# A change to a kernel

A Trainium2 kernel in Tile for eight cores. Each change is traced through the code before it is run; then its result is given, and at the end why.

## The inputs

From the reference program:

~~~python
kernel_name = 'mk_conv_seq_d2_conv_nchw64_1021e3'
~~~

The reference program's inputs, by name, type and shape, before any split over the cores:

~~~text
x: bfloat16 [16, 64, 64, 64]
L0_conv_conv_w1: bfloat16 [64, 64, 3, 3]
L0_conv_conv_b1: bfloat16 [64]
L0_conv_conv_w2: bfloat16 [64, 64, 3, 3]
L0_conv_conv_b2: bfloat16 [64]
L0_conv_in_proj_w: bfloat16 [64, 256]
L0_conv_conv1d_w: bfloat16 [128, 1, 4]
L0_conv_conv1d_b: bfloat16 [128]
L0_conv_x_proj_w: bfloat16 [128, 36]
L0_conv_dt_proj_w: bfloat16 [4, 128]
L0_conv_dt_proj_b: bfloat16 [128]
L0_conv_A_log: bfloat16 [128, 16]
L0_conv_D: bfloat16 [128]
L0_conv_out_proj_w: bfloat16 [128, 64]
L1_conv_w_cam: bfloat16 [64, 64]
L1_conv_w_q: bfloat16 [32, 64]
L1_conv_w_k: bfloat16 [32, 64]
L1_conv_w_v: bfloat16 [64, 64]
L1_conv_w_bn: bfloat16 [64, 128]
~~~

## The kernel

This version passes the check below.

~~~python
import concourse.bass as bass
import concourse.tile as tile
from concourse import mybir
from concourse.masks import make_identity
F32 = mybir.dt.float32
BF = mybir.dt.bfloat16
AF = mybir.ActivationFunctionType
ALU = mybir.AluOpType
AX = mybir.AxisListType
T = 1024
NCH = 4
NS = 16
def input_shard_spec():
    return {"x": (("core_a", "core_b", "hbm"), None, None, None)}
def kernel(tc, ins, outs):
    nc = tc.nc
    out = outs[0]
    with tc.sbuf_pool(name="sb", bufs=1) as sb, tc.psum_pool(name="ps", bufs=1) as ps:
        K(tc, nc, ins, out, sb, ps).run()
class Im:
    pass
class K:
    def __init__(self, tc, nc, ins, out, sb, ps):
        self.tc, self.nc, self.ins, self.out, self.sb, self.ps = tc, nc, ins, out, sb, ps
        self.pw = {k[8:]: v for k, v in ins.items() if k.startswith("L0_conv_")}
        self.aw = {k[8:]: v for k, v in ins.items() if k.startswith("L1_conv_")}
        self.n = 0
    def t(self, shape, dt, tag, bufs=1):
        self.n += 1
        return self.sb.tile(shape, dt, name=f"{tag}_{self.n}", tag=tag, bufs=bufs)
    def big(self):
        self.n += 1
        return self.ps.tile([128, 1024], F32, name=f"big_{self.n}", tag="big", bufs=2)
    def yb(self):
        self.n += 1
        return self.ps.tile([128, 1024], F32, name=f"y_{self.n}", tag="y", bufs=1)
    def mm(self, shape=(128, 512), dt=F32):
        self.n += 1
        return self.ps.tile(list(shape), dt, name=f"m_{self.n}", tag="m", bufs=2)
    av = mm
    def act(self, *a, **k):
        return self.tc.keep_in_program_order(self.nc.scalar.activation(*a, **k))
    def later(self, d, f):
        self.misc.setdefault(self.hs + d, []).append(f)
    def run_misc(self):
        urgent, self.urgent = self.urgent, []
        for f in urgent + self.misc.pop(self.hs, []):
            f()
    def run(self):
        self.misc, self.hs = {}, 0
        self.queue, self.urgent = [], []
        self.t_dve = self.t_act = 0.0
        self.weights()
        self.conv_alloc()
        self.conv1(0)
        self.conv1(1)
        self.conv2(0)
        self.rest_weights()
        im = [self.setup_image(0), None]
        self.pre(im[0], [0])
        self.conv1(2)
        self.conv2(1)
        steps = [(i, c, k) for i in range(2) for c in range(NCH) for k in range(NS // 2)]
        N = len(steps)
        def image1():
            im[1] = self.setup_image(1)
        at = lambda st, f: self.misc.setdefault(2 * st, []).append(f)
        at(1, lambda: self.conv1(3))
        at(2, lambda: self.conv2(2))
        at(3, lambda: self.conv2(3))
        at(4, lambda: self.pre(im[0], [1, 2, 3]))
        at(7, lambda: (image1(), self.pre(im[1], [0, 1])))
        at(9, lambda: self.pre(im[1], [2, 3]))
        self.S = {}
        for s in range(-3, N + 2):
            if s + 3 < N:
                i, c, k = steps[s + 3]
                self.loads(s + 3, im[i], c, k)
            if 0 <= s + 2 < N:
                self.da(s + 2)
            if 0 <= s + 1 < N:
                self.dbu(s + 1)
            for m in range(2):
                if s >= 0:
                    self.hs = 2 * s + m
                    self.run_misc()
                    if s < N:
                        self.scan1(s, m)
                    self.fill(2.6, 1.04)
            if 0 <= s < N:
                self.hc(s)
            if 2 <= s <= N + 1:
                self.sums(s - 2)
                i, c, k = steps[s - 2]
                if k == NS // 2 - 1:
                    self.later(1, lambda i=i, c=c: self.post(im[i], c))
        while self.misc or self.queue or self.urgent:
            self.hs += 1
            self.run_misc()
            for _ in range(3):
                if self.queue:
                    self.queue.pop(0)()
        self.send(im[0])
        self.send(im[1])
    def fill(self, dve, act):
        self.t_dve += dve
        self.t_act += act
        while self.queue and self.t_act + 0.9 <= self.t_dve:
            self.queue.pop(0)()
            self.t_act += 0.9
        if not self.queue:
            self.t_act = max(self.t_act, self.t_dve)
    def weights(self):
        nc, t, pw, aw = self.nc, self.t, self.pw, self.aw
        self.xin = t([128, 64, 64], BF, "vT", 2)
        xf = self.ins["x"].rearrange("b c h w -> (b c) h w")
        for r in range(4):
            nc.sync.dma_start(out=self.xin[:, 16 * r:16 * r + 16, :], in_=xf[:, 16 * r:16 * r + 16, :])
        idf = t([128, 128], F32, "idf")
        make_identity(nc, idf[:])
        idb = t([128, 128], BF, "idb")
        nc.vector.tensor_copy(idb[:], idf[:])
        self.idf, self.idb = idf, idb
        self.cw, self.cb, self.cbs = [], [], []
        for k in (1, 2):
            wb = t([128, 128, 9], BF, "h", 4)
            nc.gpsimd.memset(wb[:], 0.0)
            for im in range(2):
                nc.scalar.dma_start(
                    out=wb[64 * im:64 * im + 64, 64 * im:64 * im + 64, :].rearrange("p a b -> p (a b)"),
                    in_=pw[f"conv_w{k}"].rearrange("o i a b -> o (i a b)"))
            wt = t([128, 9, 128], BF, f"cwt{k}")
            for h in range(2):
                n0, n1 = (0, 4) if h == 0 else (4, 9)
                p = self.ps.tile([128, 8, 128], BF, name=f"cwp{k}{h}", tag="m", bufs=2)
                n1 = min(n1, n0 + 8)
                for j in range(n0, n1):
                    nc.tensor.transpose(p[:, j - n0, :], wb[:, :, j], idb[:])
                nc.vector.tensor_copy(wt[:, n0:n1, :], p[:, 0:n1 - n0, :])
            b0 = t([128, 1], BF, f"cb{k}b")
            for im in range(2):
                nc.scalar.dma_start(out=b0[64 * im:64 * im + 64, :], in_=pw[f"conv_b{k}"][:].unsqueeze(1))
            b1 = t([128, 1], F32, f"cb{k}f")
            nc.vector.tensor_copy(b1[:], b0[:])
            b2 = t([128, 1], F32, f"cb{k}s")
            nc.vector.tensor_scalar(b2[:], b1[:], 0.01, None, ALU.mult)
            self.cbs.append(b2)
            self.cw.append(wt)
            self.cb.append(b1)
    def rest_weights(self):
        nc, t, pw, aw = self.nc, self.t, self.pw, self.aw
        idf, idb = self.idf, self.idb
        win = t([128, 256], BF, "win")
        for im in range(2):
            nc.sync.dma_start(out=win[64 * im:64 * im + 64, :], in_=pw["in_proj_w"][:, :])
        self.win = win
        c1 = t([128, 128, 4], BF, "c1")
        nc.sync.dma_start(out=c1[:].rearrange("p d j -> p (d j)"),
                            in_=pw["conv1d_w"].rearrange("d a j -> (d a j)").unsqueeze(0).broadcast_to([128, 512]))
        wj = t([128, 4, 128], BF, "wj")
        for j in range(4):
            nc.vector.tensor_tensor(wj[:, j, :], win[:, 0:128], c1[:, :, j], ALU.mult)
        self.wj = wj
        def vec(name, key):
            b0 = t([128, 1], BF, name + "b")
            nc.sync.dma_start(out=b0[:], in_=pw[key][:].unsqueeze(1))
            b1 = t([128, 1], F32, name + "f")
            nc.vector.tensor_copy(b1[:], b0[:])
            return b1
        self.c1b = vec("c1bias", "conv1d_b")
        self.dtb = vec("dtbias", "dt_proj_b")
        Dv = vec("Dv", "D")
        self.diagD = t([128, 128], BF, "diagD")
        nc.vector.tensor_scalar(self.diagD[:], idf[:], Dv[:], None, ALU.mult)
        xp = t([128, 36], BF, "xp")
        nc.sync.dma_start(out=xp[:], in_=pw["x_proj_w"][:, :])
        self.xp = xp
        dtw = t([4, 128], BF, "dtw")
        nc.sync.dma_start(out=dtw[:], in_=pw["dt_proj_w"][:, :])
        p = self.mm((4, 128), BF)
        nc.tensor.transpose(p[:], xp[:, 0:4], idb[:])
        xpT = t([4, 128], BF, "xpT")
        nc.vector.tensor_copy(xpT[:], p[:])
        p = self.mm((128, 128))
        nc.tensor.matmul(p[:], xpT[:], dtw[:], start=True, stop=True)
        self.wdt = t([128, 128], BF, "wdt")
        nc.vector.tensor_copy(self.wdt[:], p[:])
        al = t([128, NS], BF, "al")
        alv = pw["A_log"].rearrange("(g d) n -> n d g", d=8)
        for n in range(NS):
            nc.sync.dma_start(out=al[8 * n:8 * n + 8, :], in_=alv[n])
        i8 = t([128, 8], F32, "i8")
        nc.vector.tensor_reduce(i8[:], idf[:].rearrange("p (n d) -> p d n", d=8), axis=AX.X, op=ALU.add)
        self.sel = t([128, 4, 32], BF, "sel")
        nc.vector.memset(self.sel[:], 0.0)
        for r in range(4):
            nc.vector.tensor_copy(self.sel[:, r, 8 * r:8 * r + 8], i8[:])
        alf = t([128, NS], F32, "alf")
        nc.vector.tensor_scalar(alf[:], al[:], 85.0, None, ALU.min)
        ae = t([128, NS], F32, "ae")
        self.act(ae[:], alf[:], AF.Exp)
        self.A = t([128, NS], F32, "A")
        nc.vector.tensor_scalar(self.A[:], ae[:], -1.0, None, ALU.mult)
        self.wo = t([128, 2, 64], BF, "wo")
        for im in range(2):
            nc.sync.dma_start(out=self.wo[:, im, :], in_=pw["out_proj_w"][:, :])
        wq = t([32, 64], BF, "wq")
        nc.sync.dma_start(out=wq[:], in_=aw["w_q"][:, :])
        wk = t([32, 64], BF, "wk")
        nc.sync.dma_start(out=wk[:], in_=aw["w_k"][:, :])
        p = self.mm((64, 64))
        nc.tensor.matmul(p[:], wq[:], wk[:], start=True, stop=True)
        self.gT = t([64, 2, 64], BF, "gT")
        nc.vector.tensor_copy(self.gT[:, 0, :], p[:])
        nc.vector.tensor_copy(self.gT[:, 1, :], p[:])
        ga = t([64, 64], F32, "gabs")
        g1 = t([64, 1], F32, "g1")
        self.act(ga[:], p[:], AF.Abs, accum_out=g1[:])
        p = self.mm((64, 64))
        nc.tensor.transpose(p[:], ga[:], idf[0:64, 0:64])
        g2 = t([64, 1], F32, "g2")
        nc.vector.tensor_reduce(g2[:], p[:], axis=AX.X, op=ALU.add)
        g3 = t([64, 1], F32, "g3")
        nc.vector.tensor_scalar(g3[:], g1[:], g2[:], 0.5, ALU.add, ALU.mult)
        self.gb = t([64, 128], F32, "gb")
        nc.vector.tensor_copy(self.gb[:], g3[:].to_broadcast([64, 128]))
        wc = t([64, 64], BF, "wc")
        nc.sync.dma_start(out=wc[:], in_=aw["w_cam"][:, :])
        self.wvc = t([64, 128], BF, "wvc")
        p = self.mm((64, 64), BF)
        nc.tensor.transpose(p[:], wc[:], idb[0:64, 0:64])
        nc.vector.tensor_copy(self.wvc[:, 64:128], p[:])
        wbn = t([64, 128], BF, "wbn")
        nc.sync.dma_start(out=wbn[:], in_=aw["w_bn"][:, :])
        p = self.mm((128, 64), BF)
        nc.tensor.transpose(p[:], wbn[:], idb[0:64, 0:64])
        self.wbnT = t([128, 64], BF, "wbnT")
        nc.vector.tensor_copy(self.wbnT[:], p[:])
        wv = t([128, 64], BF, "wv")
        nc.sync.dma_start(out=wv[64:128, :], in_=aw["w_v"][:, :])
        p = self.mm((64, 64))
        nc.tensor.matmul(p[:], wv[64:128, :], self.wbnT[64:128, :], start=True, stop=True)
        nc.vector.tensor_copy(self.wvc[:, 0:64], p[:])
    def conv_alloc(self):
        self.y1 = self.t([128, 64, 64], BF, "vT", 2)
        self.y2 = self.t([128, 64, 64], BF, "xk", 2)
    def conv1(self, blk):
        self.conv(self.xin, self.y1, 0, blk)
    def conv2(self, blk):
        self.conv(self.y1, self.y2, 1, blk)
    def conv(self, src, dst, k, blk):
        nc, t = self.nc, self.t
        taps = [(1, 1)] + [(a, b) for a in range(3) for b in range(3) if (a, b) != (1, 1)]
        p = self.big()
        for half in range(2):
            r0 = blk * 16 + half * 8
            po = p[:, 512 * half:512 * half + 512].rearrange("p (r w) -> p r w", w=64)
            for q, (dy, dx) in enumerate(taps):
                lo = max(r0, 1 - dy)
                hi = min(r0 + 8, 65 - dy)
                wl, wh = max(0, 1 - dx), min(64, 65 - dx)
                nc.tensor.matmul(
                    po[:, lo - r0:hi - r0, wl:wh], self.cw[k][:, dy * 3 + dx, :],
                    src[:, lo + dy - 1:hi + dy - 1, wl + dx - 1:wh + dx - 1],
                    start=(q == 0), stop=(q == 8))
        lo_ = t([128, T], F32, "da", 6)
        self.act(lo_[:], p[:], AF.Identity, bias=self.cbs[k][:], scale=0.01)
        nc.vector.scalar_tensor_tensor(dst[:, blk * 16:blk * 16 + 16, :].rearrange("p r w -> p (r w)"), p[:],
                                       self.cb[k][:], lo_[:], ALU.add, ALU.max)
    def setup_image(self, i):
        t = self.t
        im = Im()
        im.i = i
        im.u, im.zs, im.dr, im.acc = {}, {}, {}, {}
        im.xk = None
        im.carry = t([128, NS], BF, "carry", 2)
        im.xm = im.res = None
        return im
    def pre(self, im, chunks):
        nc, t = self.nc, self.t
        i = im.i
        y = self.y2[64 * i:64 * i + 64].rearrange("p r w -> p (r w)")
        pt = slice(64 * i, 64 * i + 64)
        H = (slice(0, 512), slice(512, 1024))
        us = {}
        drs = {}
        def store(name, c, src, rows):
            d = nc.dram_tensor(f"{name}_{i}_{c}", [rows, T], BF)
            nc.sync.dma_start(out=d[:, :], in_=src[:])
            im.dr[c][name] = d
        for c in chunks:
            im.dr[c] = {}
            us[c] = t([128, T], BF, "u", 3)
            p = self.big()
            for q in range(2):
                s0 = c * T + 512 * q
                for n, j in enumerate((3, 2, 1, 0)):
                    sh = 3 - j
                    lo = max(s0, sh)
                    nc.tensor.matmul(p[:, 512 * q + lo - s0:512 * q + 512], self.wj[pt, j, :],
                                     y[:, lo - sh:s0 + 512 - sh], start=(n == 0), stop=(n == 3))
            self.act(us[c][:], p[:], AF.Silu, bias=self.c1b[:])
        for c in chunks:
            z = t([128, T], BF, "zs", 2)
            p = self.big()
            for q in range(2):
                s0 = c * T + 512 * q
                nc.tensor.matmul(p[:, H[q]], self.win[pt, 128:256], y[:, s0:s0 + 512], start=True, stop=True)
            self.act(z[:], p[:], AF.Silu)
            store("zs", c, z, 128)
        for n, c in enumerate(chunks):
            u = us[c]
            store("u", c, u, 128)
            de = t([128, T], BF, "de", 2)
            p = self.big()
            for q in range(2):
                nc.tensor.matmul(p[:, H[q]], self.wdt[:], u[:, H[q]], start=True, stop=True)
            self.act(de[:], p[:], AF.Softplus, bias=self.dtb[:])
            store("de", c, de, 128)
            bcs = t([32, T], BF, "bcs", 2)
            p = self.big()
            for q in range(2):
                nc.tensor.matmul(p[0:32, H[q]], self.xp[:, 4:36], u[:, H[q]], start=True, stop=True)
            self.act(bcs[:], p[0:32, :], AF.Copy)
            store("bc", c, bcs, 32)
            def rest(c=c, u=u, de=de):
                du = t([128, T], BF, "du", 2)
                eng = nc.vector if c == 0 and i == 0 else nc.gpsimd
                eng.tensor_tensor(du[:], de[:], u[:], ALU.mult)
                store("du", c, du, 128)
            if i == 0 and c == 0:
                rest()
            else:
                rest()
        self.t_act += 3.9 * len(chunks) + 3.9
    def loads(self, s, im, c, k):
        nc, t = self.nc, self.t
        o = Im()
        self.S[s] = o
        o.im, o.c, o.k = im, c, k
        dr = im.dr[c]
        de, du, bc = dr["de"], dr["du"], dr["bc"]
        if k == 0:
            im.br = t([128, T], BF, "br", 2)
            im.cr = t([128, T], BF, "cr", 2)
            nc.sync.dma_start(out=im.br[:], in_=bc[0:16, :].unsqueeze(1).broadcast_to([16, 8, T]))
            nc.sync.dma_start(out=im.cr[:], in_=bc[16:32, :].unsqueeze(1).broadcast_to([16, 8, T]))
        if k == 2:
            im.u[c] = t([128, T], BF, "ul", 2)
            nc.sync.dma_start(out=im.u[c][:], in_=dr["u"][:, :])
            im.zs[c] = t([128, T], BF, "zl", 2)
            nc.sync.dma_start(out=im.zs[c][:], in_=dr["zs"][:, :])
        o.br, o.cr = im.br, im.cr
        dev = de[:, :].rearrange("(j r d) t -> r d j t", r=4, d=8)
        duv = du[:, :].rearrange("(j r d) t -> r d j t", r=4, d=8)
        r, jj = k // 2, k % 2
        o.dl = t([128, 2, T], BF, "dl", 3)
        o.db = t([128, 2, T], BF, "db", 4)
        for tile_, view in ((o.dl, dev), (o.db, duv)):
            for m in range(2):
                nc.sync.dma_start(out=tile_[:, m, :],
                                  in_=view[r][:, 2 * jj + m, :].unsqueeze(0).broadcast_to([16, 8, T]))
    def dbu(self, s):
        o = self.S[s]
        eng = self.nc.gpsimd if s % 4 == 3 else self.nc.vector
        eng.tensor_tensor(o.db[:], o.db[:], o.br[:].unsqueeze(1).to_broadcast([128, 2, T]), ALU.mult)
    def da(self, s):
        o = self.S[s]
        o.da = []
        for m in range(2):
            g = 4 * (2 * (o.k % 2) + m) + o.k // 2
            d = self.t([128, T], F32, "da", 6)
            self.act(d[:], o.dl[:, m, :], AF.Exp, scale=self.A[:, g:g + 1])
            o.da.append(d)
    def scan1(self, s, m):
        nc = self.nc
        o = self.S[s]
        if m == 0:
            o.h = self.t([128, 2, T], BF, "h", 4)
        n = 2 * o.k + m
        init = 0.0 if o.c == 0 else o.im.carry[:, n:n + 1]
        nc.vector.tensor_tensor_scan(o.h[:, m, :], o.da[m][:], o.db[:, m, :], init, ALU.mult, ALU.add)
    def hc(self, s):
        nc = self.nc
        o = self.S[s]
        if o.c < NCH - 1:
            nc.gpsimd.tensor_copy(o.im.carry[:, 2 * o.k:2 * o.k + 2].unsqueeze(2), o.h[:, :, T - 1:T])
        nc.gpsimd.tensor_tensor(o.h[:], o.h[:], o.cr[:].unsqueeze(1).to_broadcast([128, 2, T]), ALU.mult)
    def sums(self, s):
        nc = self.nc
        o = self.S.pop(s)
        im, c = o.im, o.c
        r, jj = o.k // 2, o.k % 2
        if o.k == 0:
            im.py = self.yb()
            for q in range(2):
                nc.tensor.matmul(im.py[:, 512 * q:512 * q + 512], self.diagD[:], im.u[c][:, 512 * q:512 * q + 512],
                                 start=True, stop=False)
        for q in range(2):
            for m in range(2):
                j = 2 * jj + m
                nc.tensor.matmul(im.py[32 * j:32 * j + 32, 512 * q:512 * q + 512], self.sel[:, r, :],
                                 o.h[:, m, 512 * q:512 * q + 512], start=False, stop=(r == 3),
                                 tile_position=(0, 32 * j))
    def post(self, im, c):
        nc, t = self.nc, self.t
        sl = slice(T * c, T * c + T)
        H = (slice(0, 512), slice(512, 1024))
        yg = t([128, T], BF, "yg", 1)
        nc.vector.tensor_tensor(yg[:], im.py[:], im.zs[c][:], ALU.mult)
        x1 = t([128, T], BF, "x1", 1)
        for q in range(2):
            p = self.mm()
            nc.tensor.matmul(p[:], self.wo[:].rearrange("p a b -> p (a b)"), yg[:, H[q]], start=True, stop=True)
            self.evac(im, x1[:, H[q]], p[:])
        def stage1():
            xm = t([64, 1], F32, "xm", 4)
            nc.vector.tensor_reduce(xm[:], x1[0:64, :], axis=AX.X, op=ALU.max, apply_absolute_value=True)
            if im.xm is not None:
                xn = t([64, 1], F32, "xm", 4)
                nc.vector.tensor_tensor(xn[:], xm[:], im.xm[:], ALU.max)
                xm = xn
            im.xm = xm
            x2 = t([64, 1], F32, "x2", 2)
            nc.vector.tensor_tensor(x2[:], xm[:], xm[:], ALU.mult)
            im.pb = self.mm((128, 1))
            nc.tensor.matmul(im.pb[:], self.gb[:], x2[:], start=True, stop=True)
        if im.xk is None:
            im.xk = t([128, 4096], BF, "xk", 2)
            im.qp = t([128, 4096], BF, "qp", 2)
            im.vT = t([128, 32, 192], BF, "vT", 2)
            nc.gpsimd.memset(im.vT[:, :, 64:128], 1.0)
        def stage2():
            s = t([128, 1], F32, "s", 2)
            nc.vector.tensor_scalar(s[:], im.pb[:], 30.0, None, ALU.is_le)
            im.s = s
            nc.vector.tensor_scalar(im.xk[:, sl], x1[:], s[:], None, ALU.mult)
            for q in range(2):
                p = self.mm()
                nc.tensor.matmul(p[:], self.gT[:].rearrange("p a b -> p (a b)"), x1[0:64, H[q]],
                                 start=True, stop=True)
                dst = im.qp[:, T * c + 512 * q:T * c + 512 * q + 512]
                if im.i == 0:
                    self.act(dst, p[:], AF.Copy, scale=s[:])
                    self.t_act += 0.5
                else:
                    nc.vector.tensor_scalar(dst, p[:], s[:], None, ALU.mult)
        def stage3():
            for h in range(2):
                p = self.mm()
                m0 = 8 * c + 4 * h
                for q in range(4):
                    m = m0 + q
                    nc.tensor.matmul(p[:, 128 * q:128 * q + 128], im.xk[0:64, 128 * m:128 * m + 128], self.wvc[:],
                                     start=True, stop=True)
                dst = im.vT[:, m0:m0 + 4, :].rearrange("p a (b e) -> p a b e", b=3)[:, :, 0:3:2, :]
                self.evac(im, dst, p[:].rearrange("p (a b e) -> p a b e", a=4, b=2))
            if c == NCH - 1:
                self.later(1, lambda: self.channel(im))
                im.ready = self.hs + 6
            self.queue += self.attn_units(im, c)
        self.later(1, stage1)
        self.later(2, stage2)
        self.later(3, stage3)
    def evac(self, im, dst, src):
        if im.i == 0:
            self.act(dst, src, AF.Copy)
            self.t_act += 0.5
        else:
            self.nc.vector.tensor_copy(dst, src)
    def attn_units(self, im, c):
        nc, t = self.nc, self.t
        last = c == NCH - 1
        units = []
        for qb in range(2 * c + 2):
            m0, m1 = (0, 8 * c + 8) if qb >= 2 * c else (8 * c, 8 * c + 8)
            units += [(qb, m, m == m0, m == m1 - 2) for m in range(m0, m1, 2)]
        pes = {}
        cur = [None]
        def energy(j):
            qb, m, _, _ = units[j]
            pes[j] = self.big()
            for g in range(2):
                nc.tensor.matmul(pes[j][:, 512 * g:512 * g + 512],
                                 im.xk[64 * g:64 * g + 64, 128 * (m + g):128 * (m + g) + 128],
                                 im.qp[64 * g:64 * g + 64, 512 * qb:512 * qb + 512], start=True, stop=True)
        def unit(j):
            qb, m, first, end = units[j]
            if j == 0:
                energy(0)
                energy(1)
            pt = t([128, 1024], BF, "P", 3)
            self.act(pt[:], pes.pop(j)[:], AF.Exp)
            if j + 2 < len(units):
                energy(j + 2)
            if first:
                cur[0] = self.av()
            po = cur[0]
            for g in range(2):
                nc.tensor.matmul(po[:], im.vT[:, m + g, 0:128], pt[:, 512 * g:512 * g + 512],
                                 start=(first and g == 0), stop=(end and g == 1))
            if end:
                def evac():
                    a = t([128, 512], F32, "acc", 9)
                    if qb not in im.acc:
                        nc.vector.tensor_copy(a[:], po[:])
                    else:
                        nc.vector.tensor_tensor(a[:], po[:], im.acc[qb][:], ALU.add)
                    im.acc[qb] = a
                    if last:
                        self.later(max(1, im.ready - self.hs + qb), lambda: self.final(im, qb))
                self.urgent.append(evac)
        return [lambda j=j: unit(j) for j in range(len(units))]
    def channel(self, im):
        nc, t = self.nc, self.t
        p = self.mm((64, 64))
        for m in range(32):
            nc.tensor.matmul(p[:], im.vT[:, m, 128:192], im.vT[:, m, 128:192], start=(m == 0), stop=(m == 31))
        e0 = t([64, 64], F32, "ce0", 2)
        e = t([64, 64], F32, "ce", 2)
        sm = t([64, 1], F32, "csm", 2)
        nm = t([64, 1], F32, "cnm", 2)
        def stage1():
            mx = t([64, 1], F32, "cmx", 2)
            nc.vector.tensor_copy(e0[:], p[:])
            nc.vector.tensor_reduce(mx[:], e0[:], axis=AX.X, op=ALU.max)
            nc.vector.tensor_scalar(nm[:], mx[:], -1.0, None, ALU.mult)
        def stage2():
            self.act(e[:], e0[:], AF.Exp, bias=nm[:], accum_out=sm[:])
        def stage3():
            r = t([64, 1], F32, "cr", 2)
            nc.vector.reciprocal(r[:], sm[:])
            at = t([64, 64], BF, "cat", 2)
            nc.vector.tensor_scalar(at[:], e[:], r[:], None, ALU.mult)
            p = self.mm((64, 64))
            nc.tensor.matmul(p[:], at[:], self.wbnT[0:64, :], start=True, stop=True)
            im.mc = t([64, 64], BF, "mc", 2)
            self.urgent.append(lambda: nc.vector.tensor_copy(im.mc[:], p[:]))
        self.urgent.append(stage1)
        self.later(2, stage2)
        self.later(3, stage3)
    def final(self, im, qb):
        nc, t = self.nc, self.t
        a = im.acc[qb]
        pT = self.mm((128, 4, 128))
        for j in range(4):
            nc.tensor.transpose(pT[:, j, :], a[:, 128 * j:128 * j + 128], self.idf[:])
        def stage1():
            r = t([128, 4], F32, "fr", 2)
            nc.vector.reciprocal(r[:], pT[:, :, 64])
            w = t([128, 4, 64], BF, "fw", 2)
            nc.vector.tensor_tensor(w[:], pT[:, :, 0:64], r[:].unsqueeze(2).to_broadcast([128, 4, 64]), ALU.mult)
            pf = self.mm((64, 512))
            qs = slice(512 * qb, 512 * qb + 512)
            nc.tensor.matmul(pf[:], im.mc[:], im.xk[0:64, qs], start=True, stop=False)
            nc.tensor.matmul(pf[:], self.idb[0:64, 0:64], im.xk[0:64, qs], start=False, stop=False)
            for j in range(4):
                nc.tensor.matmul(pf[:, 128 * j:128 * j + 128], w[:, j, :], self.idb[:], start=False, stop=(j == 3))
            self.urgent.append(lambda: stage2(pf))
        def stage2(pf):
            if im.res is None:
                im.mine = nc.dram_tensor(f"mine_{im.i}", [64, 4096], BF)
            im.res = t([64, 512], BF, "res", 2)
            nc.vector.tensor_copy(im.res[:], pf[:])
            nc.sync.dma_start(out=im.mine[:, 512 * qb:512 * qb + 512], in_=im.res[:])
        self.urgent.append(stage1)
    def send(self, im):
        nc = self.nc
        from concourse.kernels.custom_comms.mesh import tile_mesh_allgather_device
        ev = nc.dram_tensor(f"every_{im.i}", [8, 64, 4096], BF)
        tile_mesh_allgather_device(self.tc, ev[:, :, :], im.mine[:, :], replica_groups=[list(range(8))])
        o = self.out.rearrange("(r i) c h w -> r i c (h w)", i=2)
        nc.sync.dma_start(out=o[:, im.i], in_=ev[:, :, :])
~~~

## The check

Each version is built for the chip and then run in the instruction-level simulator with its race detector on. The run must end, and the outputs must be finite and agree with the reference within bounds. A version can fail by a data race, a semaphore race, a deadlock, NaN or inf, wrong values, a read of memory that it has not written, or a refusal by the build. The simulator fills memory that was never written with NaN and refuses most reads of bytes that still belong to an earlier tile. Tile gives a tile its slot at its first write; tiles of one tag take their slots in the order in which the code first writes them, while other ready work may be reordered; a deadlock over slots is found when the kernel is built.

## Change 1, to the kernel above

~~~diff
--- before.py
+++ after.py
@@ -40,6 +40,10 @@
     av = mm
     def act(self, *a, **k):
         return self.tc.keep_in_program_order(self.nc.scalar.activation(*a, **k))
+    def mul(self, *a, **k):
+        return self.tc.keep_in_program_order(self.nc.tensor.matmul(*a, **k))
+    def tra(self, *a, **k):
+        return self.tc.keep_in_program_order(self.nc.tensor.transpose(*a, **k))
     def later(self, d, f):
         self.misc.setdefault(self.hs + d, []).append(f)
     def run_misc(self):
@@ -135,7 +139,7 @@
                 p = self.ps.tile([128, 8, 128], BF, name=f"cwp{k}{h}", tag="m", bufs=2)
                 n1 = min(n1, n0 + 8)
                 for j in range(n0, n1):
-                    nc.tensor.transpose(p[:, j - n0, :], wb[:, :, j], idb[:])
+                    self.tra(p[:, j - n0, :], wb[:, :, j], idb[:])
                 nc.vector.tensor_copy(wt[:, n0:n1, :], p[:, 0:n1 - n0, :])
             b0 = t([128, 1], BF, f"cb{k}b")
             for im in range(2):
@@ -178,11 +182,11 @@
         dtw = t([4, 128], BF, "dtw")
         nc.sync.dma_start(out=dtw[:], in_=pw["dt_proj_w"][:, :])
         p = self.mm((4, 128), BF)
-        nc.tensor.transpose(p[:], xp[:, 0:4], idb[:])
+        self.tra(p[:], xp[:, 0:4], idb[:])
         xpT = t([4, 128], BF, "xpT")
         nc.vector.tensor_copy(xpT[:], p[:])
         p = self.mm((128, 128))
-        nc.tensor.matmul(p[:], xpT[:], dtw[:], start=True, stop=True)
+        self.mul(p[:], xpT[:], dtw[:], start=True, stop=True)
         self.wdt = t([128, 128], BF, "wdt")
         nc.vector.tensor_copy(self.wdt[:], p[:])
         al = t([128, NS], BF, "al")
@@ -209,7 +213,7 @@
         wk = t([32, 64], BF, "wk")
         nc.sync.dma_start(out=wk[:], in_=aw["w_k"][:, :])
         p = self.mm((64, 64))
-        nc.tensor.matmul(p[:], wq[:], wk[:], start=True, stop=True)
+        self.mul(p[:], wq[:], wk[:], start=True, stop=True)
         self.gT = t([64, 2, 64], BF, "gT")
         nc.vector.tensor_copy(self.gT[:, 0, :], p[:])
         nc.vector.tensor_copy(self.gT[:, 1, :], p[:])
@@ -217,7 +221,7 @@
         g1 = t([64, 1], F32, "g1")
         self.act(ga[:], p[:], AF.Abs, accum_out=g1[:])
         p = self.mm((64, 64))
-        nc.tensor.transpose(p[:], ga[:], idf[0:64, 0:64])
+        self.tra(p[:], ga[:], idf[0:64, 0:64])
         g2 = t([64, 1], F32, "g2")
         nc.vector.tensor_reduce(g2[:], p[:], axis=AX.X, op=ALU.add)
         g3 = t([64, 1], F32, "g3")
@@ -228,18 +232,18 @@
         nc.sync.dma_start(out=wc[:], in_=aw["w_cam"][:, :])
         self.wvc = t([64, 128], BF, "wvc")
         p = self.mm((64, 64), BF)
-        nc.tensor.transpose(p[:], wc[:], idb[0:64, 0:64])
+        self.tra(p[:], wc[:], idb[0:64, 0:64])
         nc.vector.tensor_copy(self.wvc[:, 64:128], p[:])
         wbn = t([64, 128], BF, "wbn")
         nc.sync.dma_start(out=wbn[:], in_=aw["w_bn"][:, :])
         p = self.mm((128, 64), BF)
-        nc.tensor.transpose(p[:], wbn[:], idb[0:64, 0:64])
+        self.tra(p[:], wbn[:], idb[0:64, 0:64])
         self.wbnT = t([128, 64], BF, "wbnT")
         nc.vector.tensor_copy(self.wbnT[:], p[:])
         wv = t([128, 64], BF, "wv")
         nc.sync.dma_start(out=wv[64:128, :], in_=aw["w_v"][:, :])
         p = self.mm((64, 64))
-        nc.tensor.matmul(p[:], wv[64:128, :], self.wbnT[64:128, :], start=True, stop=True)
+        self.mul(p[:], wv[64:128, :], self.wbnT[64:128, :], start=True, stop=True)
         nc.vector.tensor_copy(self.wvc[:, 0:64], p[:])
     def conv_alloc(self):
         self.y1 = self.t([128, 64, 64], BF, "vT", 2)
@@ -259,7 +263,7 @@
                 lo = max(r0, 1 - dy)
                 hi = min(r0 + 8, 65 - dy)
                 wl, wh = max(0, 1 - dx), min(64, 65 - dx)
-                nc.tensor.matmul(
+                self.mul(
                     po[:, lo - r0:hi - r0, wl:wh], self.cw[k][:, dy * 3 + dx, :],
                     src[:, lo + dy - 1:hi + dy - 1, wl + dx - 1:wh + dx - 1],
                     start=(q == 0), stop=(q == 8))
@@ -297,7 +301,7 @@
                 for n, j in enumerate((3, 2, 1, 0)):
                     sh = 3 - j
                     lo = max(s0, sh)
-                    nc.tensor.matmul(p[:, 512 * q + lo - s0:512 * q + 512], self.wj[pt, j, :],
+                    self.mul(p[:, 512 * q + lo - s0:512 * q + 512], self.wj[pt, j, :],
                                      y[:, lo - sh:s0 + 512 - sh], start=(n == 0), stop=(n == 3))
             self.act(us[c][:], p[:], AF.Silu, bias=self.c1b[:])
         for c in chunks:
@@ -305,7 +309,7 @@
             p = self.big()
             for q in range(2):
                 s0 = c * T + 512 * q
-                nc.tensor.matmul(p[:, H[q]], self.win[pt, 128:256], y[:, s0:s0 + 512], start=True, stop=True)
+                self.mul(p[:, H[q]], self.win[pt, 128:256], y[:, s0:s0 + 512], start=True, stop=True)
             self.act(z[:], p[:], AF.Silu)
             store("zs", c, z, 128)
         for n, c in enumerate(chunks):
@@ -314,13 +318,13 @@
             de = t([128, T], BF, "de", 2)
             p = self.big()
             for q in range(2):
-                nc.tensor.matmul(p[:, H[q]], self.wdt[:], u[:, H[q]], start=True, stop=True)
+                self.mul(p[:, H[q]], self.wdt[:], u[:, H[q]], start=True, stop=True)
             self.act(de[:], p[:], AF.Softplus, bias=self.dtb[:])
             store("de", c, de, 128)
             bcs = t([32, T], BF, "bcs", 2)
             p = self.big()
             for q in range(2):
-                nc.tensor.matmul(p[0:32, H[q]], self.xp[:, 4:36], u[:, H[q]], start=True, stop=True)
+                self.mul(p[0:32, H[q]], self.xp[:, 4:36], u[:, H[q]], start=True, stop=True)
             self.act(bcs[:], p[0:32, :], AF.Copy)
             store("bc", c, bcs, 32)
             def rest(c=c, u=u, de=de):
@@ -394,12 +398,12 @@
         if o.k == 0:
             im.py = self.yb()
             for q in range(2):
-                nc.tensor.matmul(im.py[:, 512 * q:512 * q + 512], self.diagD[:], im.u[c][:, 512 * q:512 * q + 512],
+                self.mul(im.py[:, 512 * q:512 * q + 512], self.diagD[:], im.u[c][:, 512 * q:512 * q + 512],
                                  start=True, stop=False)
         for q in range(2):
             for m in range(2):
                 j = 2 * jj + m
-                nc.tensor.matmul(im.py[32 * j:32 * j + 32, 512 * q:512 * q + 512], self.sel[:, r, :],
+                self.mul(im.py[32 * j:32 * j + 32, 512 * q:512 * q + 512], self.sel[:, r, :],
                                  o.h[:, m, 512 * q:512 * q + 512], start=False, stop=(r == 3),
                                  tile_position=(0, 32 * j))
     def post(self, im, c):
@@ -411,7 +415,7 @@
         x1 = t([128, T], BF, "x1", 1)
         for q in range(2):
             p = self.mm()
-            nc.tensor.matmul(p[:], self.wo[:].rearrange("p a b -> p (a b)"), yg[:, H[q]], start=True, stop=True)
+            self.mul(p[:], self.wo[:].rearrange("p a b -> p (a b)"), yg[:, H[q]], start=True, stop=True)
             self.evac(im, x1[:, H[q]], p[:])
         def stage1():
             xm = t([64, 1], F32, "xm", 4)
@@ -424,7 +428,7 @@
             x2 = t([64, 1], F32, "x2", 2)
             nc.vector.tensor_tensor(x2[:], xm[:], xm[:], ALU.mult)
             im.pb = self.mm((128, 1))
-            nc.tensor.matmul(im.pb[:], self.gb[:], x2[:], start=True, stop=True)
+            self.mul(im.pb[:], self.gb[:], x2[:], start=True, stop=True)
         if im.xk is None:
             im.xk = t([128, 4096], BF, "xk", 2)
             im.qp = t([128, 4096], BF, "qp", 2)
@@ -437,7 +441,7 @@
             nc.vector.tensor_scalar(im.xk[:, sl], x1[:], s[:], None, ALU.mult)
             for q in range(2):
                 p = self.mm()
-                nc.tensor.matmul(p[:], self.gT[:].rearrange("p a b -> p (a b)"), x1[0:64, H[q]],
+                self.mul(p[:], self.gT[:].rearrange("p a b -> p (a b)"), x1[0:64, H[q]],
                                  start=True, stop=True)
                 dst = im.qp[:, T * c + 512 * q:T * c + 512 * q + 512]
                 if im.i == 0:
@@ -451,7 +455,7 @@
                 m0 = 8 * c + 4 * h
                 for q in range(4):
                     m = m0 + q
-                    nc.tensor.matmul(p[:, 128 * q:128 * q + 128], im.xk[0:64, 128 * m:128 * m + 128], self.wvc[:],
+                    self.mul(p[:, 128 * q:128 * q + 128], im.xk[0:64, 128 * m:128 * m + 128], self.wvc[:],
                                      start=True, stop=True)
                 dst = im.vT[:, m0:m0 + 4, :].rearrange("p a (b e) -> p a b e", b=3)[:, :, 0:3:2, :]
                 self.evac(im, dst, p[:].rearrange("p (a b e) -> p a b e", a=4, b=2))
@@ -481,7 +485,7 @@
             qb, m, _, _ = units[j]
             pes[j] = self.big()
             for g in range(2):
-                nc.tensor.matmul(pes[j][:, 512 * g:512 * g + 512],
+                self.mul(pes[j][:, 512 * g:512 * g + 512],
                                  im.xk[64 * g:64 * g + 64, 128 * (m + g):128 * (m + g) + 128],
                                  im.qp[64 * g:64 * g + 64, 512 * qb:512 * qb + 512], start=True, stop=True)
         def unit(j):
@@ -497,7 +501,7 @@
                 cur[0] = self.av()
             po = cur[0]
             for g in range(2):
-                nc.tensor.matmul(po[:], im.vT[:, m + g, 0:128], pt[:, 512 * g:512 * g + 512],
+                self.mul(po[:], im.vT[:, m + g, 0:128], pt[:, 512 * g:512 * g + 512],
                                  start=(first and g == 0), stop=(end and g == 1))
             if end:
                 def evac():
@@ -515,7 +519,7 @@
         nc, t = self.nc, self.t
         p = self.mm((64, 64))
         for m in range(32):
-            nc.tensor.matmul(p[:], im.vT[:, m, 128:192], im.vT[:, m, 128:192], start=(m == 0), stop=(m == 31))
+            self.mul(p[:], im.vT[:, m, 128:192], im.vT[:, m, 128:192], start=(m == 0), stop=(m == 31))
         e0 = t([64, 64], F32, "ce0", 2)
         e = t([64, 64], F32, "ce", 2)
         sm = t([64, 1], F32, "csm", 2)
@@ -533,7 +537,7 @@
             at = t([64, 64], BF, "cat", 2)
             nc.vector.tensor_scalar(at[:], e[:], r[:], None, ALU.mult)
             p = self.mm((64, 64))
-            nc.tensor.matmul(p[:], at[:], self.wbnT[0:64, :], start=True, stop=True)
+            self.mul(p[:], at[:], self.wbnT[0:64, :], start=True, stop=True)
             im.mc = t([64, 64], BF, "mc", 2)
             self.urgent.append(lambda: nc.vector.tensor_copy(im.mc[:], p[:]))
         self.urgent.append(stage1)
@@ -544,7 +548,7 @@
         a = im.acc[qb]
         pT = self.mm((128, 4, 128))
         for j in range(4):
-            nc.tensor.transpose(pT[:, j, :], a[:, 128 * j:128 * j + 128], self.idf[:])
+            self.tra(pT[:, j, :], a[:, 128 * j:128 * j + 128], self.idf[:])
         def stage1():
             r = t([128, 4], F32, "fr", 2)
             nc.vector.reciprocal(r[:], pT[:, :, 64])
@@ -552,10 +556,10 @@
             nc.vector.tensor_tensor(w[:], pT[:, :, 0:64], r[:].unsqueeze(2).to_broadcast([128, 4, 64]), ALU.mult)
             pf = self.mm((64, 512))
             qs = slice(512 * qb, 512 * qb + 512)
-            nc.tensor.matmul(pf[:], im.mc[:], im.xk[0:64, qs], start=True, stop=False)
-            nc.tensor.matmul(pf[:], self.idb[0:64, 0:64], im.xk[0:64, qs], start=False, stop=False)
+            self.mul(pf[:], im.mc[:], im.xk[0:64, qs], start=True, stop=False)
+            self.mul(pf[:], self.idb[0:64, 0:64], im.xk[0:64, qs], start=False, stop=False)
             for j in range(4):
-                nc.tensor.matmul(pf[:, 128 * j:128 * j + 128], w[:, j, :], self.idb[:], start=False, stop=(j == 3))
+                self.mul(pf[:, 128 * j:128 * j + 128], w[:, j, :], self.idb[:], start=False, stop=(j == 3))
             self.urgent.append(lambda: stage2(pf))
         def stage2(pf):
             if im.res is None:
~~~

### Trace

1. The diff, hunk by hunk.
 - Hunk 1 adds `mul` and `tra`, which wrap `nc.tensor.matmul` and `nc.tensor.transpose` in `keep_in_program_order`, as `act` wraps the ScalarE instruction.
 - `weights` and `rest_weights`: transposes and small products into tag "m" (2 slots) are renamed.
 - `conv`: the nine taps into "big" (2 slots).
 - `pre`: four groups of matmuls into "big".
 - `sums`: diagD and sel matmuls into "y" (1 slot), the sel ones reading `o.h` (tag "h", 4 slots).
 - `post`: wo, gb, gT and wvc products into "m".
 - `attn_units`: energies into "big", value products into "m".
 - `channel`: the 32-matmul sum and the `at` product, both in "m".
 - `final`: transposes into `pT`, six matmuls into `pf`.
 - No shape, index, operand, flag or tag changes. The only new thing is an order over TensorE instructions.

2. Operand legality and names. `mul` and `tra` pass `*a, **k` through, including `tile_position`. Neither name is used as another attribute of `K`. Every operand is the former one, so no space or hardware rule is touched.

3. What can break. A TensorE instruction that waits now holds back every TensorE instruction written after it. If all the releases it needs come from earlier-written instructions, no cycle arises. The places to examine are therefore slots whose release is written after the instruction that needs the slot.

4. Tag "big". Could a `pre` tile meet live energies? `pre` runs once before the loop and then at hs 8, 14 and 18. The first post comes from `sums(7)` at s=9, where hs=19, so it runs at hs 20 and its stage3 at 23. Units start after that. Within units, `pes.pop(j)` is read before `energy(j + 2)`, and the last two units request no further energy. Every release is written earlier, so "big" holds.

5. Tag "y". `sums(8)` stands at the end of s=10. The read of `sums(7)`'s `py` is in `post` at hs 20, which is s=10, m=0. It is written earlier.

6. Tag "m". Here readers are deferred through `urgent`. Suppose old `po` has ended, `pb` is live and a new `av()` is first written before either reader is written. The readers are `evac` and the `is_le`, both on VectorE, which carries no program-order wrapper. Neither needs a later TensorE result directly, so these readers may run ahead. `evac` also takes an "acc" slot (9). Eight live accumulators plus one suffice, and `final` is scheduled one hs after a late `evac`, before image 1 has two evacuations. No cycle appears here.

7. "P" (3 slots) and "h" in the steady state. `pt` is released by value matmuls written earlier. For "h", step s is released by `sums(s)` at the end of iteration s+2. The tile of step s+4 is first written at s+4, so in code order it fits. It does, however, make scan s+4 depend on `sums(s)` on TensorE.

8. The chain through `channel` remains. Does the new `self.mul(p[:], at[:], self.wbnT[0:64, :], ...)` wait on something written later? `at` needs `r = t([64, 1], F32, "cr", 2)`. The tag "cr" is also the tag of `im.cr = t([128, T], BF, "cr", 2)` in `loads`. Both share two slots.

9. When is this `r` written? Image 0, chunk 3 covers steps 24 to 31. `sums(31)` runs at s=33 with hs=67, so `post` runs at 68 and stages 1, 2 and 3 at 69, 70 and 71. `channel` runs at 72, its stage1 at 73, stage2 at 74, and stage3 at 75. hs 75 is s=37, m=1.

10. Who owns the "cr" slots then? Image 1, chunk 0 covers steps 32 to 39; its `im.cr` was loaded at s=29 (step 32). Image 1, chunk 1 begins at step 40, loaded by `loads(s + 3, ...)` at s=37, before the m loop. The first-write order is therefore the chunk 0 tile, the chunk 1 tile, then `r`. The earlier tile of steps 24 to 31 is freed by `hc(31)`, and its slot goes to the chunk 1 tile. `r` is third and must wait for the tile of steps 32 to 39. Its last reader is `hc(39)`: `nc.gpsimd.tensor_tensor(o.h[:], o.h[:], o.cr[:]...)`, written two iterations later.

11. Does `hc(39)` depend on TensorE work written after the `at` product? `hc(39)` reads `o.h` of step 39, from `scan1(39, ...)`. That h tile needs one of four slots. `sums(34)` stands at the end of s=36, before stage3, so tile 34 can be freed. Tiles 35, 36, 37 and 38 then fill the slots, and tile 39 needs one of them.

12. Those tiles are released by `sums(35)`, at the end of s=37, and later `sums`. Stage3 runs inside `run_misc` at hs 75, before `self.sums(s - 2)` of that same iteration. The `at` product therefore precedes the sel matmuls of `sums(35)` in program order.

13. Closing the loop: `at` product waits for `at`; `at` waits for the reciprocal into `r`; `r` waits for the chunk 0 "cr" tile; that waits for `hc(39)`; that waits for scan 39; that waits for an "h" slot; that waits for `sums(35)`; and `sums(35)` is now ordered behind the `at` product. Every link is forced.

14. Why the former code escapes: `sums` matmuls carried no order against the `at` product, so steps 35 to 39 could finish while `r` waited. VectorE is not wrapped, so scan 39 may overtake the reciprocal. The body of `keep_in_program_order` is not printed; its name and its use in `act` are what the order rests on.

15. Could another slot serve `r`? The chunk 1 tile lives until `hc(47)`, which is later still. Tag "cr" has only two buffers at both calls. There is no exit.

16. Weighing. Data dependencies are still tracked and accumulation flags are unchanged, so races and wrong values have no source. The cycle through "cr", "h" and ordered TensorE holds on every schedule and concerns slots, so the forecast is that the build reports a deadlock.

Verdict before the run: it deadlocks (chance of passing: 4 in 100).

### Result

The version deadlocked.

~~~text
concourse.bass_interp.DeadlockException: Deadlock detected!
Tile zl_739_2741 (needed by I-2742, InstDMACopy from kernel.py::356) is waiting for a slot of tag 'zl' of pool 'sb' (bufs=2); all of that tag's slots are held by zl_473_1819, zl_597_2257.
Tile br_845_3110 (needed by I-3112, InstDMACopy from kernel.py::350) is waiting for a slot of tag 'br' of pool 'sb' (bufs=2); all of that tag's slots are held by br_564_2150, br_702_2614.
Tile ul_877_3224 (needed by I-3225, InstDMACopy from kernel.py::354) is waiting for a slot of tag 'ul' of pool 'sb' (bufs=2); all of that tag's slots are held by ul_596_2255, ul_738_2739.
Tile cr_575_2182 (needed by I-2183, InstReciprocal from kernel.py::536) is waiting for a slot of tag 'cr' of pool 'sb' (bufs=2); all of that tag's slots are held by cr_444_1722, cr_565_2151.
Tile h_602_2270 (needed by I-2271, InstTensorScalarPtr from kernel.py::386) is waiting for a slot of tag 'h' of pool 'sb' (bufs=4); all of that tag's slots are held by h_542_2040, h_556_2116, h_570_2166, h_589_2225.
Tile db_612_2308 (needed by I-2311, InstDMACopy from kernel.py::365) is waiting for a slot of tag 'db' of pool 'sb' (bufs=4); all of that tag's slots are held by db_548_2069, db_567_2155, db_585_2212, db_599_2260.
Tile dl_621_2345 (needed by I-2347, InstDMACopy from kernel.py::365) is waiting for a slot of tag 'dl' of pool 'sb' (bufs=3); all of that tag's slots are held by dl_584_2211, dl_598_2259, dl_611_2307.
If the tiles on a line above must be live at the same time, raise bufs= for their tag or give some of them another tag.
Core 0, ins I-2185, InstTensorScalarPtr from kernel.py::538 deadlocked waiting for instruction I-2183, InstReciprocal from kernel.py::536 to complete in instruction I-2185
Core 0, ins I-2187, InstMatmult from kernel.py::44 deadlocked waiting for instruction I-2185, InstTensorScalarPtr from kernel.py::538 to complete in instruction I-2187
[cut]
~~~

## Trying a fix

Step 13 found this loop. The reciprocal I-2183 waits for cr_575 while cr_444 and cr_565 hold both slots; h_602, step 39's tile, waits behind four held "h" slots; I-2185 and the `at` product I-2187 wait in turn. The message is cut.

~~~diff
--- before.py
+++ after.py
@@ -533,5 +533,5 @@
             self.act(e[:], e0[:], AF.Exp, bias=nm[:], accum_out=sm[:])
         def stage3():
-            r = t([64, 1], F32, "cr", 2)
+            r = t([64, 1], F32, "cmx", 2)
             nc.vector.reciprocal(r[:], sm[:])
             at = t([64, 64], BF, "cat", 2)
~~~

Tag "cmx" holds only `mx`, with the same shape and two slots. Each image writes `mx`, then `r`; earlier occupants have all their readers written earlier. The `at` product then no longer waits for scan 39, and `sums(35)` can follow. No SBUF bytes are added. The remaining risk is a second cycle through tag "m", but its deferred readers run on VectorE and need no later TensorE result. Chance of passing: 88 in 100.

The patched version passed the check.

The run confirms that the renamed tag ends the deadlock and that no second fault shows in the check; the patched version was not run on a chip. The printed lines stop before any `sums` matmul, so the wait of `sums(35)` behind I-2187 is read from the code and the diff; the pass of the patch, which keeps that order, agrees with it. The patch cures the fault and keeps every `self.mul` and `self.tra`. It gives up little: `mx` and `r` of the two images now take turns in two slots. Another tag for `im.cr` in `loads` would be another place to mend; no run tested it.

## Why change 1 failed

The deciding rule stands with the check: a tag's tiles are first written in the code's order, and a deadlock over slots is found at the build. A small tile that borrows a large tile's tag also borrows its waits. Before the change the shared tag was harmless, because the `sums` matmuls could run ahead of the `at` product.

On a chip. The build stops while the instructions are being ordered, so no program exists and nothing reaches a chip.

The trace in hindsight. Steps 8 to 13 decided it, with step 10 naming the tile that holds the slot and step 12 the release that comes too late.

Step 14 rests on the name `keep_in_program_order`, whose body is not printed; the result agrees with that reading. The doubts that steps 4 to 7 closed about "big", "y", "m", "P" and "h" are settled for this build by the patched version, which passed with the same TensorE order.

To carry over. When a change forces one engine's instructions into written order, take each tag for whose slots a tile may have to wait, above all one shared by unrelated tiles. Check whether freeing the slot needs work on that engine that is written after an instruction of the same engine which itself waits, directly or through other engines, for the tile.
